# A change to a kernel

A Trainium2 kernel in raw Bass. Each change is traced through the code before it is run; then its result is given, and at the end why.

## The inputs

From the reference program:

~~~python
kernel_name = 'mk_gnn_preln_d2_gnn_r8_997d68'
~~~

The reference program's inputs, by name, type and shape:

~~~text
x: float32 [6250, 128]
src: int32 [100000]
dst: int32 [100000]
edge_attr_128: float32 [100000, 128]
L0_gnn_W1: float32 [2, 128, 128]
L0_gnn_b1: float32 [2, 128]
L0_gnn_gamma: float32 [2, 128]
L0_gnn_beta: float32 [2, 128]
L0_gnn_W2: float32 [2, 128, 128]
L0_gnn_b2: float32 [2, 128]
L1_gnn_w1a: float32 [128, 128]
L1_gnn_b1a: float32 [128]
L1_gnn_w1b: float32 [128, 128]
L1_gnn_b1b: float32 [128]
L1_gnn_eps1: float32 []
L1_gnn_w2a: float32 [128, 128]
L1_gnn_b2a: float32 [128]
L1_gnn_w2b: float32 [128, 128]
L1_gnn_b2b: float32 [128]
L1_gnn_eps2: float32 []
~~~

## The kernel

This version passes the check below. Parts that the changes do not touch are left out, as marked.

~~~python
from contextlib import ExitStack
from itertools import accumulate, groupby
from math import sqrt
import concourse.bass as bass
from concourse import mybir
ALU = mybir.AluOpType
ACT = mybir.ActivationFunctionType
AX_X = mybir.AxisListType.X
F32 = mybir.dt.float32
I32 = mybir.dt.int32
I16 = mybir.dt.int16
F16 = mybir.dt.float16
BF16 = mybir.dt.bfloat16
P = 128
NODES = 6250
EDGES = 100000
D = 128
EPP = 4
SUP = P * EPP
SUPERS = -(-EDGES // SUP)
TAIL_START = EDGES - SUP
OVERLAP = SUPERS * SUP - EDGES
SLOTS = 4
TURNS = SUPERS // SLOTS
HALVES = (range(0, 2), range(2, SLOTS))
WINDOWS = len(HALVES)
PAIRED = SUPERS // 2
WIN = 160
BLOCKS = -(-NODES // P)
# ... lines 30 to 33 left out
FIRST = P
SECOND = SUPERS - FIRST
# ... lines 36 to 39 left out
CW = 40
CB = BLOCKS * CW
CBANKS = -(-CB // 512)
IOTA = CB // 2
def unit_sizes():
    sizes, c = [], 0
    while c < CHUNKS:
        n = 1
        while n < 16 and c + n < CHUNKS:
            a, b = c * P / EDGES, (c + n + 1) * P / EDGES
            degree = EDGES / (NODES * (a + b))
            if NODES * (b * b - a * a) + 1 + 0.9 * sqrt((n + 1) * P) / degree > CW - 1:
# ... lines 52 to 56 left out
UNIT_SIZES = unit_sizes()
UNITS = len(UNIT_SIZES)
UNIT_END = list(accumulate(UNIT_SIZES))
UNIT_OF = [k for k, n in enumerate(UNIT_SIZES) for _ in range(n)]
# ... lines 61 to 64 left out
KEPT_TURNS = TURNS - SKIP
LEFT_PAIRS = KEPT_TURNS // 2
UPG = 12
KEPT = (LEFT_PAIRS + 1) * UPG
RING = 3
CELL_RING = 6
EDGE_TURNS = 2 * TURNS
RAW_TURNS = 2
RAW_CHUNKS = SLOTS * EPP
LAYER_UNITS = [min(range(UNITS), key=lambda k: abs(2 * UNIT_END[k] - CHUNKS)) + 1, UNITS]
LAYER_CHUNKS = [0] + [UNIT_END[k - 1] for k in LAYER_UNITS]
COUNT_TURNS = TURNS - 1 - RAW_TURNS
def turn_chunks(n):
    layer, k = divmod(n, TURNS)
    c0, c1 = LAYER_CHUNKS[layer], LAYER_CHUNKS[layer + 1]
    at = [c0 + (c1 - c0) * min(max(t - RAW_TURNS, 0), COUNT_TURNS) // COUNT_TURNS for t in (k, k + 1)]
    return range(at[0], at[1])
def slot_chunks(n, u):
    chunks = turn_chunks(n)
    return [c for i, c in enumerate(chunks) if 1 + i * (SLOTS - 1) // len(chunks) == u]
# ... lines 85 to 88 left out
MOST_CHUNKS = max(len(turn_chunks(n)) for n in range(EDGE_TURNS))
SPLIT = [(0, 13), (13, 25), (25, 37), (37, BLOCKS)]
HALF_B = SPLIT[1][1]
PARTS = 3
LN_EPS = 1e-5
BN_EPS = 1e-5
LAYERS = 4
assert SUPERS % SLOTS == 0 and OVERLAP % EPP == 0 and SECOND <= P
assert FIRST <= COUNTED < SUPERS and UNITS == KEPT and KEPT_TURNS % 2 == 1 and SKIP % 2 == 0
assert CB % 2 == 0 and IOTA <= 1024 and MOST_CHUNKS <= CELL_RING and EPP * D == 512
assert CBANKS == 4 and UPG * CW <= 512 and HALF_B * UPG >= CELL_RING * BLOCKS // 2
def group_blocks(g):
    return range(g * GB, min((g + 1) * GB, BLOCKS))
def group_cols(g):
    return g * GB * P, len(group_blocks(g)) * P
def real_cols(g):
    c0, n = group_cols(g)
    return min(n, NODES - c0)
def gnn_kernel(nc, x, src, dst, edge_attr, W1, b1, gamma, beta, W2, b2,
               w1a, b1a, w1b, b1b, eps1, w2a, b2a, w2b, b2b, eps2, out):
    with ExitStack() as ctx:
        ctx.enter_context(nc.allow_non_contiguous_dma(reason="columns of biases"))
        def sb(name, shape, dt=F32):
            return ctx.enter_context(nc.sbuf_tensor(name, shape, dt))
        def sem(name):
            return ctx.enter_context(nc.semaphore(name))
        count_store = nc.dram_tensor("count_store", [KEPT, P, CB], F16, kind="Internal").ap()
# ... lines 116 to 122 stand in the diff
        bias_first = sb("bias_first", [P, LAYERS])
        bias_second = sb("bias_second", [P, LAYERS])
        bn_gamma = sb("bn_gamma", [P, 2])
        bn_beta = sb("bn_beta", [P, 2])
# ... lines 127 to 154 left out
        reached_f = spare[:, PAIRED:PAIRED + BLOCKS]
        chunk_f = spare[:, SUP + 2 * SUPERS:SUP + 2 * SUPERS + 2 * CHUNKS].rearrange("o (m c) -> o m c", m=2)
        plan_f = sb("plan_f", [1, 4])
# ... lines 158 to 161 left out
        rows_x = sb("rows_x", [P, BLOCKS, D])
        rows_h = sb("rows_h", [P, BLOCKS, D])
        acc = sb("acc", [P, ACC])
        hid_rows = hid[:, :].rearrange("p (b d) -> p b d", d=D)
        ln_tmp = sb("ln_tmp", [P, 3, BLOCKS])
        ln_neg_mean = sb("ln_neg_mean", [P, BLOCKS])
        ln_var = sb("ln_var", [P, BLOCKS])
        ln_rstd = sb("ln_rstd", [P, BLOCKS])
# ... lines 170 to 175 left out
        idx = sb("idx", [P, 2, SLOTS, EPP], I32)
        xg = sb("xg", [P, 2, SLOTS, EPP, D])
        first_i = sb("first_i", [1, 2, WINDOWS], I32)
        hot = hid[:, 0:2 * SLOTS * EPP * WIN].rearrange("p (q u j w) -> p q u j w", q=2, u=SLOTS, j=EPP)
        late_hot = rows_h[:, :, :].rearrange("p b d -> p (b d)")[:, 0:2 * SLOTS * EPP * WIN].rearrange(
            "p (q c w) -> p q c w", q=2, w=WIN)
        cell_room = sb("cell_room", [P, max(UPG * HALF_B * CW, CELL_RING * CB)], F16)
        cells = cell_room[:, 0:CELL_RING * CB].rearrange("p (r c) -> p r c", c=CB)
        counts = [cell_room[:, 0:UPG * HALF_B * CW].rearrange("p (s c) -> p s c", s=UPG),
                  hid[:, :].bitcast(F16)[:, 0:UPG * (BLOCKS - HALF_B) * CW].rearrange("p (s c) -> p s c", s=UPG)]
        product = sb("product", [P, UPG, CW])
        count_out = sb("count_out", [P, 2, CB], F16)
        xp_room = sb("xp_room", [P, BLOCKS * PARTS * D], BF16)
        xp = xp_room[:, :].rearrange("p (b q d) -> p b q d", q=PARTS, d=D)
# ... lines 190 to 192 left out
        ln_stats = xp_room[:, LN0:LN0 + 12 * BLOCKS].bitcast(F32).rearrange("p (b k) -> p b k", k=6)
        RING0 = LN0 + 5 * D
        ea = xp_room[:, RING0:RING0 + 2 * RING * SLOTS * EPP * D].bitcast(F32).rearrange(
            "p (t u j d) -> p t u j d", t=RING, u=SLOTS, j=EPP)
        psG = ctx.enter_context(nc.psum_tensor("psG", [P, 4, 512], F32))
        psA = ctx.enter_context(nc.psum_tensor("psA", [P, 4, 512], F32))
        iota_bank = psG[:, 2, :].bitcast(I16)
        ea_stage = psG[:, 3, 0:EPP * D]
# ... lines 201 to 237 left out
        first_done = sem("first_done")
# ... lines 239 to 252 left out
        firsts_ready = [sem(f"firsts_ready{q}") for q in range(2)]
# ... lines 254 to 265 left out
        firsts_set = [sem(f"firsts_set{q}") for q in range(2)]
        hot_set = [sem(f"hot_set{q}") for q in range(2)]
        scattered = [sem(f"scattered{q}") for q in range(2)]
        window_added = sem("window_added")
        windows_opened = sem("windows_opened")
# ... lines 271 to 274 left out
        cells_used = sem("cells_used")
# ... lines 276 to 278 left out
        row_gathered = [[sem(f"row_gathered{q}_{h}") for h in range(WINDOWS)] for q in range(2)]
# ... lines 280 to 294 left out
        def load_rounds(eng):
            eng.wait_ge(rounds_ready, 1)
            return eng.value_load(plan_i[0:1, 0:1], min_val=1, max_val=BLOCKS)
        def load_plan(eng):
            eng.wait_ge(plan_ready, 2)
            return (eng.value_load(plan_i[0:1, 1:2], min_val=0, max_val=SKIP),
                    eng.value_load(plan_i[0:1, 2:3], min_val=LEFT_PAIRS, max_val=TURNS // 2),
                    eng.value_load(plan_i[0:1, 3:4], min_val=0, max_val=1))
        def uses_before(layer, q, pairs):
# ... lines 304 to 309 stand in the diff
            return (layer - 2) * (pairs * pair_adds(rounds) + rounds * WINDOWS + (2 * WINDOWS + UPG))
        block = ctx.enter_context(nc.Block())
        @block.sync
        def _(sp):
            def load_indices(arr, k, loaded):
                half = FIRST * SUP
                sp.dma_start(raw[:, k, :], arr[0:half].rearrange("(s e) -> s e", e=SUP)).then_inc(loaded, 16)
                sp.dma_start(raw[0:SECOND - 1, k + 1, :],
                             arr[half:half + (SECOND - 1) * SUP].rearrange("(s e) -> s e", e=SUP)).then_inc(loaded, 16)
                sp.dma_start(raw[SECOND - 1:SECOND, k + 1, :],
                             arr[TAIL_START:EDGES].rearrange("(s e) -> s e", s=1)).then_inc(loaded, 16)
            load_indices(src, 0, src_loaded)
            sp.wait_ge(pad_cleared, 1)
            for g in range(GROUPS):
                b0, nb = g * GB, len(group_blocks(g))
                if g < GROUPS - 1:
                    sp.dma_start(rows_x[:, b0:b0 + nb, :],
                                 x[b0 * P:(b0 + nb) * P, :].rearrange("(b p) d -> p b d", p=P)).then_inc(x_loaded[g], 16)
                else:
                    sp.dma_start(rows_x[0:LAST_BLOCK, b0, :], x[b0 * P:NODES, :]).then_inc(x_loaded[g], 16)
            load_indices(dst, 2, dst_loaded)
            for l in range(2):
                sp.dma_start(w_first[:, l, :], W1[l]).then_inc(params_loaded, 16)
                sp.dma_start(w_second[:, l, :], W2[l]).then_inc(params_loaded, 16)
                for dst_col, a in ((bias_first[:, l:l + 1], b1), (bias_second[:, l:l + 1], b2),
                                   (bn_gamma[:, l:l + 1], gamma), (bn_beta[:, l:l + 1], beta)):
                    sp.dma_start(dst_col, a[l:l + 1, :].rearrange("o d -> d o")).then_inc(params_loaded, 16)
            for k, a in enumerate((w1a, w1b, w2a, w2b)):
                sp.dma_start(w_rows[:, k, :], a).then_inc(params_loaded, 16)
            for dst_col, a in ((bias_first[:, 2:3], b1a), (bias_second[:, 2:3], b1b), (bias_first[:, 3:4], b2a)):
                sp.dma_start(dst_col, a.rearrange("(d o) -> d o", o=1)).then_inc(params_loaded, 16)
            sp.dma_start(bias_last[:, :], b2b.rearrange("(o d) -> o d", o=1).broadcast_to((P, D))).then_inc(params_loaded, 16)
            for k, a in enumerate((eps1, eps2)):
                sp.dma_start(eps_col[:, k:k + 1],
                             a.rearrange("(o e) -> o e", o=1).broadcast_to((P, 1))).then_inc(params_loaded, 16)
            def load_turn(n):
                k, t = n % TURNS, n % RING
                e0 = k * SLOTS * SUP
                most = SLOTS - 1
                sp.dma_start(ea[:, t, 0:most, :, :].rearrange("p u j d -> p u (j d)"),
# ... lines 350 to 352 left out
                sp.dma_start(ea[:, t, most, :, :].rearrange("p j d -> p (j d)"),
                             edge_attr[e1:e1 + SUP, :].rearrange("(p j) d -> p (j d)", j=EPP)
                             ).then_inc(ea_loaded[t], 16)
            def store_table(version):
                for g in range(GROUPS):
                    b0, nb = g * GB, len(group_blocks(g))
                    sp.wait_ge(rows_ready, version * LG + g + 1)
                    sp.dma_start(table_b[:, b0:b0 + nb, :], rows_h[:, b0:b0 + nb, :]).then_inc(table_written, 16)
            def edges(layer):
                for n in range(layer * TURNS, (layer + 1) * TURNS):
                    for k in units_in(turn_chunks(n)):
                        sp.wait_ge(count_evicted, k + 1)
                        sp.dma_start(count_store[k], count_out[:, k % 2, :]).then_inc(count_stored[k % 2], 16)
                    if n + RING < EDGE_TURNS:
                        sp.wait_ge(scattered[n % 2], sp.snap(rounds * (n // 2 + 1) + 1))
                        load_turn(n + RING)
            def load_half(layer, k, h):
                group = 0 if isinstance(k, int) else sp.snap(k * use).with_bounds(min_val=0, max_val=LEFT_PAIRS)
                n = sp.snap(k + groups_before(layer, pairs) + 1)
                b = (slice(0, HALF_B * CW), slice(HALF_B * CW, CB))[h]
                sp.wait_ge(counts_used[h], n)
                sp.dma_start(counts[h][:, :, :],
                             count_store[bass.DynSlice(group * UPG, UPG), :, b].rearrange("s p c -> p s c")
                             ).then_inc(counts_loaded[h], 16)
            def load_counts(layer):
                sp.wait_ge(parts_ready, (layer - 1) * NSPLIT)
                load_half(layer, 0, 1)
                with sp.Fori(0, pairs) as k:
# ... lines 381 to 385 left out
                load_turn(n)
            rounds = load_rounds(sp)
            edges(0)
            store_table(1)
            edges(1)
            skipped, pairs, use = load_plan(sp)
            sp.wait_ge(cells_used, CHUNKS)
            for h in range(2):
                sp.wait_ge(count_stored[h], 16 * len(range(h, UNITS, 2)))
            load_half(2, 0, 0)
            store_table(2)
            load_counts(2)
            load_half(3, 0, 0)
            store_table(3)
            load_counts(3)
            for g in range(GROUPS):
                b0, nb = g * GB, len(group_blocks(g))
                sp.wait_ge(rows_ready, LAYERS * LG + g + 1)
                if g < GROUPS - 1:
                    sp.dma_start(out[b0 * P:(b0 + nb) * P, :].rearrange("(b p) d -> p b d", p=P),
                                 rows_h[:, b0:b0 + nb, :]).then_inc(out_written, 16)
                else:
                    sp.dma_start(out[b0 * P:NODES, :], rows_h[0:LAST_BLOCK, b0, :]).then_inc(out_written, 16)
            sp.wait_ge(out_written, 16 * GROUPS)
        @block.gpsimd
        def _(pool):
            nc.gpsimd.memset(rows_x[:, BLOCKS - 1, :], 0.0).then_inc(pad_cleared, 1)
            nc.gpsimd.memset(acc[:, PADDED:ACC], 0.0).then_inc(consts_made, 1)
            nc.gpsimd.memset(small_eps[:, :], LN_EPS).then_inc(consts_made, 1)
            nc.gpsimd.memset(ident[:, :], 0.0).then_inc(consts_made, 1)
            pool.wait_ge(consts_made, 3)
# ... lines 417 to 423 stand in the diff
            for layer in range(2):
                if layer == 1:
                    pool.wait_ge(table_written, 16 * GROUPS * 2)
                for n in range(layer * TURNS, (layer + 1) * TURNS):
                    if n == RAW_TURNS:
                        pool.wait_ge(table_written, 16 * GROUPS)
                    for u in range(SLOTS):
# ... lines 431 to 433 left out
                        for j in range(EPP):
                            s = (n % TURNS) * SLOTS + u
# ... lines 436 to 439 left out
            rounds = load_rounds(pool)
            skipped, pairs, use = load_plan(pool)
            for layer in range(2, LAYERS):
                pool.wait_ge(table_written, 16 * GROUPS * (layer + 1))
                def turn(k, q):
                    m = pool.snap(k + uses_before(layer, q, pairs))
                    pool.wait_ge(idx_ready[q], pool.snap(k + groups_before(layer, pairs) + 1))
                    pool.wait_ge(reduced[q], pool.snap(m * rounds + 1))
                    pool.sem_inc(slots_opened, 1)
# ... lines 449 to 454 left out
                with pool.Fori(0, pairs) as k:
# ... lines 456 to 459 left out
        def _(act):
            act.sem_inc(products_out, 1)
            for half in range(2):
                rows = (FIRST, SECOND)[half]
                act.wait_ge(src_turned, half + 1)
                act.copy(src_all[:, half * FIRST:half * FIRST + rows, :].rearrange("p s j -> p j s"),
                         psG[:, half, :].rearrange("p (j s) -> p j s", j=EPP)[:, :, 0:rows]).then_inc(src_ready, 1)
# ... lines 467 to 483 left out
            def units_out(chunks):
                for k in units_in(chunks):
                    act.wait_ge(cells_used, UNIT_END[k])
# ... lines 487 to 490 left out
            def stage_attributes(i):
# ... lines 492 to 494 left out
                act.copy(ea_stage, ea[:, n % RING, u, :, :].rearrange("p j d -> p (j d)")).then_inc(ea_staged, 1)
# ... lines 496 to 525 left out
            def counted_edges(layer):
# ... lines 527 to 532 left out
                def product_out(k, adds):
                    g = act.snap(k + groups_before(layer, pairs))
                    act.wait_ge(counts_used[1], act.snap(g + 2))
                    act.wait_ge(added, act.snap(adds + 1))
# ... lines 537 to 594 left out
            for g in range(GROUPS):
                c0, w = group_cols(g)
                act.wait_ge(cols_turned, g + 1)
                act.copy(acc[:, c0:c0 + w], psG[:, g % 4, 0:w]).then_inc(cols_ready, 1)
            centre_raw(0)
            act.wait_ge(weights_turned, 1)
            for k in range(4):
                dst_w = (w_first, w_second)[k % 2]
                act.copy(dst_w[:, 2 + k // 2, :], psG[:, 1, k * P:(k + 1) * P]).then_inc(weights_ready, 1)
            centre_raw(1)
            act.wait_ge(params_loaded, PARAMS)
            for layer in range(LAYERS):
                if layer < 2:
                    edges(layer)
                else:
                    if layer == 2:
                        rounds = load_rounds(act)
# ... lines 612 to 619 left out
        def _(dve):
            steps = [0]
            def link(ins):
                steps[0] += 1
                ins.then_inc(vec, 1)
                dve.wait_ge(vec, steps[0])
            dve.sem_inc(added, 1)
            halves = ((0, FIRST), (1, SECOND))
            dve.wait_ge(src_loaded, 48)
            for h, rows in halves:
                nc.vector.tensor_copy(flt[0:rows, h, :], raw[0:rows, h, :]).then_inc(src_float, 1)
# ... lines 631 to 634 left out
            def norm_rows(q):
# ... lines 636 to 653 left out
                for g in range(GROUPS + LAG):
                    if g < GROUPS:
# ... lines 656 to 658 left out
                        nc.vector.tensor_tensor(rows_h[:, b0:b0 + nb, :], rows_h[:, b0:b0 + nb, :],
                                                ln_rstd[:, b0:b0 + nb].unsqueeze(2).broadcast_to((P, nb, D)),
                                                ALU.mult).then_inc(rows_ready, 1)
                    if q == 1 and g >= LAG:
                        c0, w = group_cols(g - LAG)
                        dve.wait_ge(cols_turned, LG + g - LAG + 1)
                        nc.vector.tensor_scalar(acc[:, c0:c0 + w], psG[:, (g - LAG) % 4, 0:w], one_eps[:, 0:1], None,
                                                ALU.mult).then_inc(cols_ready, 1)
            def raw_statistics(n):
# ... lines 668 to 672 left out
                link(last)
# ... lines 674 to 677 left out
                link(nc.vector.tensor_tensor(raw_tmp[:, 2, :], sq(0), sq(1), ALU.add))
                nc.vector.tensor_scalar(raw_neg_mean, raw_tmp[:, 0, :], -0.5, None, ALU.mult)
                link(nc.vector.scalar_tensor_tensor(out=raw_var, in0=raw_tmp[:, 1, :], scalar=0.25,
# ... lines 681 to 683 left out
            def raw_sums(n):
# ... lines 685 to 688 left out
                for u in range(SLOTS):
                    dve.wait_ge(raw_centred, n * SLOTS + u + 1)
                    for j in range(EPP):
                        c = u * EPP + j
                        last = nc.vector.scalar_tensor_tensor(
                            out=ea[:, n, u, j, :], in0=xg[:, n, u, j, :], scalar=raw_rstd[:, c:c + 1],
                            in1=ea[:, n, u, j, :], op0=ALU.mult, op1=ALU.add)
                    last.then_inc(summed, 1)
            def window_add(window, first, width):
                cols = acc[:, bass.DynSlice(first, width)]
                return nc.vector.tensor_tensor(cols, cols, window, ALU.add)
            def set_iota():
                words = IOTA // 2
                link(nc.vector.tensor_scalar(iota_bank.bitcast(I32)[:, 0:words], iota_c.bitcast(I32)[:, 0:words], 0, None,
                                             ALU.bitwise_or))
            def clear_windows(layer):
                if layer == 0:
                    dve.wait_ge(weights_ready, 4)
                dve.wait_ge(rows_ready, (layer + 1) * LG)
                nc.vector.memset(psG[:, 0:2, :], 0.0).then_inc(windows_cleared, 1)
# ... lines 709 to 728 stand in the diff
                loc = loc_all[:, super0:super0 + SLOTS, :].rearrange("p s j -> p (s j)")
                nc.vector.scalar_tensor_tensor(
                    out=hot[:, q, :, :, :].rearrange("p u j w -> p (u j) w"),
                    in0=loc.unsqueeze(2).broadcast_to((P, SLOTS * EPP, WIN)),
                    scalar=round_off[:, bass.DynSlice(r, 1)],
                    in1=iota_bank[:, 0:WIN].unsqueeze(1).broadcast_to((P, SLOTS * EPP, WIN)),
                    op0=ALU.subtract, op1=ALU.is_equal).then_inc(hot_set[q], 1)
            def chunk_rows(n):
                chunks = turn_chunks(n)
                if not chunks:
                    return
                slot = hots(n) % 2
                if n >= 2 and turn_chunks(n - 2):
                    dve.wait_ge(cells_used, turn_chunks(n - 2)[-1] + 1)
                elif hots(n) > 2:
                    dve.wait_ge(cells_used, [c for t in range(n - RAW_TURNS) for c in turn_chunks(t)][-1] + 1)
                nc.vector.tensor_tensor(
                    src_hot[:, slot, 0:len(chunks), :],
                    iota_bank[:, 0:P].unsqueeze(1).broadcast_to((P, len(chunks), P)),
                    src_lo_all[:, chunks[0]:chunks[-1] + 1].unsqueeze(2).broadcast_to((P, len(chunks), P)),
                    ALU.is_equal).then_inc(src_hot_ready, 1)
            def chunk_cells(c):
                if c >= CELL_RING:
                    dve.wait_ge(cells_used, c - CELL_RING + 1)
                for h in range(2):
                    nc.vector.tensor_scalar(cells[:, c % CELL_RING, h * IOTA:(h + 1) * IOTA], iota_bank[:, 0:IOTA],
                                            float(h * IOTA), cell_all[:, c:c + 1], ALU.add, ALU.is_equal
                                            ).then_inc(cells_ready, 1)
            def slot_sum(n, u):
                dve.wait_ge(ea_staged, (n - RAW_TURNS) * SLOTS + u + 1)
                dve.wait_ge(gathered[n % 2][u], 16 * EPP * (n // 2 + 1))
                nc.vector.tensor_tensor(ea[:, n % RING, u, :, :].rearrange("p j d -> p (j d)"), ea_stage,
                                        xg[:, n % 2, u, :, :].rearrange("p j d -> p (j d)"),
# ... lines 762 to 789 stand in the diff
                m = dve.snap((k + uses_before(layer, q, pairs)) * rounds)
                a = dve.snap(k * pair_adds(rounds) + q * (rounds * WINDOWS + UPG) + adds_before(layer, pairs, rounds))
# ... lines 792 to 798 stand in the diff
                    loc = loc_all[:, bass.DynSlice(super0, SLOTS), :].rearrange("p s j -> p (s j)")
                    nc.vector.scalar_tensor_tensor(
                        out=late_hot[:, q, :, :], in0=loc.unsqueeze(2).broadcast_to((P, SLOTS * EPP, WIN)),
                        scalar=round_off[:, bass.DynSlice(r, 1)],
                        in1=iota_bank[:, 0:WIN].unsqueeze(1).broadcast_to((P, SLOTS * EPP, WIN)),
                        op0=ALU.subtract, op1=ALU.is_equal).then_inc(hot_ready[q], 1)
            def add_units(layer, k, adds):
                group = dve.snap(k * use).with_bounds(min_val=0, max_val=LEFT_PAIRS)
                firsts = [dve.value_load(unit_i[0:1, bass.DynSlice(group * UPG + w, 1)],
                                         min_val=0, max_val=NODES) for w in range(UPG)]
                dve.wait_ge(products_out, dve.snap(k + (groups_before(layer, pairs) + 2)))
                for w, first in enumerate(firsts):
                    dve.wait_ge(added, dve.snap(adds + (w + 1)))
                    window_add(product[:, w, :], first, CW).then_inc(added, 1)
            def counted_edges(layer):
                dve.wait_ge(table_written, 16 * LG * (layer + 1))
                nc.vector.memset(psG[:, 0:2, :], 0.0).then_inc(windows_cleared, 1)
                nc.vector.memset(first_i[:, :, :], 0).then_inc(windows_cleared, 1)
                dve.wait_ge(windows_cleared, 2 * (layer + 1))
                set_iota()
                before = dve.snap(adds_before(layer, pairs, rounds) + 0 * rounds)
                late_windows(layer, 0, 0)
                with dve.Fori(0, pairs) as k:
                    add_units(layer, k, dve.snap(k * pair_adds(rounds) + rounds * WINDOWS + before))
                    late_windows(layer, k, 1)
# ... lines 824 to 832 stand in the diff
                        a, b = SPLIT[c]
                        dve.wait_ge(hi_ready, (layer - 2) * NSPLIT + c + 1)
                        nc.vector.scalar_tensor_tensor(out=hid_rows[:, a:b, :], in0=rows_h[:, a:b, :],
                                                       scalar=use_counts[:, 0:1], in1=xp[:, a:b, 0, :],
# ... lines 837 to 842 left out
            def mlp(layer):
# ... lines 844 to 859 left out
                if layer == 1:
                    for g in range(GROUPS + 1):
                        if g < GROUPS:
                            b0, nb = g * GB, len(group_blocks(g))
                            dve.wait_ge(rows_turned, layer * LG + g + 1)
                            nc.vector.tensor_tensor(rows_x[:, b0:b0 + nb, :], rows_x[:, b0:b0 + nb, :],
                                                    psG[:, g % 4, 0:nb * P].rearrange("p (b d) -> p b d", d=D), ALU.add
# ... lines 867 to 870 left out
                    link(last)
# ... lines 872 to 902 left out
            link(last)
            norm_rows(0)
            dve.wait_ge(dst_loaded, 48)
            for h, rows in halves:
                f = flt[0:rows, 2 + h, :]
                st = win_stat[0:rows, h, :]
                chunk = chunk_stat[0:rows, h, :]
                by_chunk = f.rearrange("p (j e) -> p j e", j=EPP)
                link(nc.vector.tensor_copy(f, raw[0:rows, 2 + h, :]))
                nc.vector.tensor_reduce(chunk[:, 0:EPP], by_chunk, AX_X, ALU.min)
                link(nc.vector.tensor_reduce(chunk[:, EPP:2 * EPP], by_chunk, AX_X, ALU.max))
                nc.vector.tensor_reduce(st[:, 0:1], chunk[:, 0:EPP], AX_X, ALU.min)
                link(nc.vector.tensor_reduce(st[:, 1:2], chunk[:, EPP:2 * EPP], AX_X, ALU.max))
# ... lines 916 to 918 left out
            for h, rows in halves:
                dve.wait_ge(loc_turned, h + 1)
                nc.vector.tensor_copy(loc_all[:, h * FIRST:h * FIRST + rows, :].rearrange("p s j -> p j s"),
                                      psG[:, 2 + h, :].rearrange("p (j s) -> p j s", j=EPP)[:, :, 0:rows]
# ... lines 923 to 925 left out
            link(nc.vector.tensor_copy(base_f[:, :], psA[0:1, 0, 0:SUPERS]))
            pair = lambda t, k, n: t[:, 0:2 * n].rearrange("o (u k) -> o u k", k=2)[:, :, k]
            nc.vector.tensor_tensor(pair_f[:, :], pair(base_f, 0, PAIRED), pair(base_f, 1, PAIRED), ALU.min)
            link(nc.vector.tensor_tensor(last_f[:, :], base_f[:, :], psA[0:1, 1, 0:SUPERS], ALU.add))
            link(nc.vector.tensor_tensor(pair_last_f[:, :], pair(last_f, 0, PAIRED), pair(last_f, 1, PAIRED), ALU.max))
            for k in range(2):
                nc.vector.tensor_tensor(pair(shift_f, k, PAIRED), pair(base_f, k, PAIRED), pair_f[:, :],
                                        ALU.subtract).then_inc(shift_ready, 1)
# ... lines 934 to 940 stand in the diff
            raw_statistics(1)
            by_super = chunk_f[:, :, :].rearrange("o m (s j) -> o m s j", j=EPP)
            for k, m, j, nj, bank, at in STAT_COLS:
                nc.vector.tensor_copy(by_super[:, m, :, j:j + nj],
# ... lines 945 to 953 left out
            for k0, nk, c0, m in UNIT_RUNS:
                nc.vector.tensor_copy(cell_shift_f[:, c0:c0 + nk * m].rearrange("o (u c) -> o u c", c=m),
                                      unit_f[:, 0, k0:k0 + nk].unsqueeze(2).broadcast_to((1, nk, m))).then_inc(unit_step, 1)
# ... lines 957 to 959 left out
            nc.vector.tensor_tensor(cell_shift_f.rearrange("o (s j) -> o s j", j=EPP),
                                    base_f[:, 0:COUNTED].unsqueeze(2).broadcast_to((1, COUNTED, EPP)),
                                    cell_shift_f.rearrange("o (s j) -> o s j", j=EPP), ALU.subtract).then_inc(cell_shift_ready, 1)
            link(nc.vector.tensor_reduce(plan_f[:, 2:3], unit_f[:, 2, :], AX_X, ALU.max))
            nc.vector.tensor_scalar(plan_f[:, 3:4], plan_f[:, 2:3], float(CW), None, ALU.is_lt).then_inc(flag_ready, 1)
            dve.wait_ge(flag_ready, 1)
            nc.vector.tensor_copy(plan_i[:, 3:4], plan_f[:, 3:4])
            nc.vector.tensor_scalar(plan_i[:, 1:2], plan_f[:, 3:4], float(SKIP), None, ALU.mult).then_inc(plan_ready, 1)
            nc.vector.tensor_scalar(plan_i[:, 2:3], plan_f[:, 3:4], -float(SKIP // 2), float(TURNS // 2), ALU.mult,
# ... lines 969 to 973 left out
            for h, rows in CHUNK_ROWS:
                bank, at = CHUNK_COLS[0][h]
                nc.vector.tensor_copy(src_c[:, h * FIRST:h * FIRST + rows, :].rearrange("p s j -> p j s"),
                                      psG[:, bank, at:at + EPP * rows].rearrange("p (j s) -> p j s", j=EPP)).then_inc(src_cells, 1)
# ... lines 978 to 982 left out
            for h, rows in CHUNK_ROWS:
                bank, at = CHUNK_COLS[1][h]
                part = slice(h * FIRST, h * FIRST + rows)
                nc.vector.scalar_tensor_tensor(
                    out=cell_all[:, :].rearrange("p (s j) -> p j s", j=EPP)[:, :, part],
                    in0=src_hi.rearrange("p s j -> p j s")[:, :, part], scalar=float(CW),
                    in1=psG[:, bank, at:at + EPP * rows].rearrange("p (j s) -> p j s", j=EPP),
# ... lines 990 to 1004 left out
            rounds = load_rounds(dve)
            for q in range(2):
                dve.sem_inc(firsts_set[q], 1)
                dve.sem_inc(firsts_ready[q], 1)
            dve.sem_inc(window_added, 1)
# ... lines 1010 to 1028 left out
        def _(pe):
            for q in range(2):
                pe.sem_inc(scattered[q], 1)
                pe.sem_inc(reduced[q], 1)
            for h in range(2):
                pe.sem_inc(counts_used[h], 1)
            pe.wait_ge(consts_made, 4)
            def turn_indices(tables, ready, bank0, done):
                for h, rows in ((0, FIRST), (1, SECOND)):
                    pe.wait_ge(ready, h + 1)
                    for j in range(EPP):
                        last = nc.tensor.transpose(psG[:, bank0 + h, j * P:j * P + rows],
                                                   flt[0:rows, tables + h, j::EPP], ident[0:rows, 0:rows])
# ... lines 1042 to 1044 left out
            def turn_rows(q):
                for g in range(GROUPS):
# ... lines 1047 to 1049 left out
                    for k, b in enumerate(group_blocks(g)):
                        last = nc.tensor.transpose(psG[:, g % 4, k * P:(k + 1) * P], rows_h[:, b, :], ident[:, :])
                    last.then_inc(cols_turned, 1)
            def build_counts(n):
                chunks = turn_chunks(n)
                for i, c in enumerate(chunks):
                    k = UNIT_OF[c]
                    first, end = UNIT_END[k] - UNIT_SIZES[k], UNIT_END[k]
                    if i == 0:
                        pe.wait_ge(src_hot_ready, hots(n))
                    if c == first and k > 0:
                        pe.wait_ge(count_evicted, k)
                    pe.wait_ge(cells_ready, 2 * (c + 1))
                    for bank in range(CBANKS):
                        c0 = bank * 512
                        w = min(512, CB - c0)
                        last = nc.tensor.matmul(psA[:, bank, 0:w], src_hot[:, hots(n) % 2, i, :],
                                                cells[:, c % CELL_RING, c0:c0 + w], start=(c == first), stop=(c == end - 1))
                    last.then_inc(cells_used, 1)
# ... lines 1069 to 1075 stand in the diff
                        for u in slots:
                            for j in range(EPP):
                                last = nc.tensor.matmul(
                                    psG[:, q, h * WIN:(h + 1) * WIN], ea[:, t, u, j, :], hot[:, q, u, j, :],
                                    start=(u == slots[0] and j == 0), stop=(u == slots[-1] and j == EPP - 1))
                    last.then_inc(scattered[q], 1)
            def edges(layer):
                for n in range(layer * TURNS, (layer + 1) * TURNS):
                    build_counts(n)
                    edge_windows(layer, n)
            def multiply_counts(layer, k, h):
                out_cols = psA[:, 0, 0:UPG * CW].rearrange("p (s c) -> p s c", s=UPG)
# ... lines 1088 to 1092 left out
                blocks = (range(0, HALF_B), range(HALF_B, BLOCKS))[h]
                for i, b in enumerate(blocks):
                    for part in range(PARTS):
                        last = nc.tensor.matmul(out_cols, xp[:, b, part, :], counts[h][:, :, i * CW:(i + 1) * CW],
                                                start=(b == 0 and part == 0), stop=(b == BLOCKS - 1 and part == PARTS - 1))
                last.then_inc(counts_used[h], 1)
            def late_windows(layer, k, q):
                uses = pe.snap(k + uses_before(layer, q, pairs))
                landed = pe.snap((uses + 1) * (16 * EPP * len(HALVES[0])))
                m = pe.snap(uses * rounds + 1)
                with pe.Fori(0, rounds) as r:
                    pe.wait_ge(hot_ready[q], pe.snap(m + r))
                    for h, slots in enumerate(HALVES):
                        pe.wait_ge(row_gathered[q][h], landed)
                        for u in slots:
                            for j in range(EPP):
                                last = nc.tensor.matmul(
                                    psG[:, q, h * WIN:(h + 1) * WIN], xg[:, q, u, j, :], late_hot[:, q, u * EPP + j, :],
                                    start=(u == slots[0] and j == 0), stop=(u == slots[-1] and j == EPP - 1))
                    last.then_inc(reduced[q], 1)
            def counted_edges(layer):
# ... lines 1114 to 1116 left out
                with pe.Fori(0, pairs) as k:
# ... lines 1118 to 1121 left out
            def mlp(layer):
                if layer < 2:
                    pe.wait_ge(window_added, pe.snap(rounds * ((layer + 1) * TURNS * WINDOWS) + ((layer + 1) * 2 * WINDOWS + 1)))
                    pe.wait_ge(count_evicted, LAYER_UNITS[layer])
                else:
                    pe.wait_ge(added, pe.snap(adds_before(layer + 1, pairs, rounds) + 1))
# ... lines 1128 to 1218 left out
            nc.tensor.matmul(psA[:, 2, 0:1], ones_row[0:1, :], plan_f[0:1, 3:4], start=True, stop=True).then_inc(flag_turned, 1)
            pe.wait_ge(weights_ready, 4)
            rounds = load_rounds(pe)
# ... lines 1222 to 1249 left out
~~~

## The check

Each version is built for the chip and then run in the instruction-level simulator with its race detector on. The run must end, and the outputs must be finite and agree with the reference within bounds. A version can fail by a data race, a semaphore race, a deadlock, NaN or inf, wrong values, a read of memory that it has not written, or a refusal by the build. The simulator fills memory that was never written with NaN and refuses most reads of bytes that still belong to an earlier tile.

## Change 1, to the kernel above

~~~diff
--- before.py
+++ after.py
@@ -116,7 +116,7 @@
         table = nc.dram_tensor("node_table", [PADDED, D], F32, kind="Internal").ap()
         ident = sb("ident", [P, P])
         iota_c = sb("iota_c", [P, IOTA], I16)
-        round_off = sb("round_off", [P, BLOCKS])
+        round_off = sb("round_off", [P, BLOCKS + 1])
         ones_row = sb("ones_row", [1, P])
         w_first = sb("w_first", [P, LAYERS, D])
         w_second = sb("w_second", [P, LAYERS, D])
@@ -304,6 +304,8 @@
             return (layer - 2) * (pairs + (1 - q))
         def groups_before(layer, pairs):
             return (layer - 2) * (pairs + 1)
+        def spare_sets(layer, q):
+            return 1 if layer == 1 and q == (TURNS - 1) % 2 else 0
         def pair_adds(rounds):
             return rounds * (2 * WINDOWS) + UPG
         def adds_before(layer, pairs, rounds):
@@ -417,7 +419,7 @@
             nc.gpsimd.affine_select(out=ident[:, :], in_=ident[:, :], compare_op=ALU.not_equal, fill=1.0,
                                     base=0, pattern=[[-1, P]], channel_multiplier=1).then_inc(consts_made, 1)
             nc.gpsimd.iota(iota_c[:, :], pattern=[[1, IOTA]], base=0, channel_multiplier=0).then_inc(more_consts, 1)
-            nc.gpsimd.iota(round_off[:, :], pattern=[[WIN, BLOCKS]], base=0, channel_multiplier=0,
+            nc.gpsimd.iota(round_off[:, :], pattern=[[WIN, BLOCKS + 1]], base=0, channel_multiplier=0,
                            allow_small_or_imprecise_dtypes=True).then_inc(more_consts, 1)
             nc.gpsimd.memset(ones_row[:, :], 1.0).then_inc(more_consts, 1)
             pool.wait_ge(src_ready, 2)
@@ -709,20 +711,23 @@
                 nc.vector.memset(first_i[:, :, :], 0).then_inc(windows_cleared, 1)
                 dve.wait_ge(windows_cleared, 2 * (layer + 1))
                 set_iota()
-            def add_windows(q, uses, adds):
+            def first_columns(q):
+                dve.sem_inc(windows_opened, 1)
+                return [dve.value_load(first_i[0:1, q, h:h + 1], min_val=0, max_val=NODES) for h in range(WINDOWS)]
+            def add_windows(layer, q, uses, adds):
+                dve.wait_ge(firsts_set[q], dve.snap(uses + (spare_sets(layer, q) + 1)))
+                firsts = first_columns(q)
                 dve.wait_ge(scattered[q], dve.snap(uses + 1))
-                dve.wait_ge(firsts_set[q], dve.snap(uses + 1))
-                dve.sem_inc(windows_opened, 1)
-                for h in range(WINDOWS):
-                    first = dve.value_load(first_i[0:1, q, h:h + 1], min_val=0, max_val=NODES)
+                for h, first in enumerate(firsts):
                     dve.wait_ge(window_added, dve.snap(adds + h + 1))
                     window_add(psG[:, q, h * WIN:(h + 1) * WIN], first, WIN).then_inc(window_added, 1)
             def windows_of(layer, n, r):
+                uses = dve.snap(rounds * (n // 2) + r)
+                add_windows(layer, n % 2, uses, dve.snap((rounds * n + r) * WINDOWS + layer * 2 * WINDOWS))
+                set_windows(n, r)
+            def set_windows(n, r):
                 q, super0 = n % 2, (n % TURNS) * SLOTS
                 pair0 = super0 // 2
-                uses = dve.snap(rounds * (n // 2) + r)
-                adds = dve.snap((rounds * n + r) * WINDOWS + layer * 2 * WINDOWS)
-                add_windows(q, uses, adds)
                 nc.vector.tensor_scalar(first_i[:, q, :], pair_f[:, pair0:pair0 + WINDOWS],
                                         round_off[0:1, bass.DynSlice(r, 1)], float(NODES),
                                         ALU.add, ALU.min).then_inc(firsts_set[q], 1)
@@ -762,28 +767,35 @@
                                         ALU.add).then_inc(summed, 1)
             def edges(layer):
                 clear_windows(layer)
-                for n in range(layer * TURNS, (layer + 1) * TURNS):
+                final = (layer + 1) * TURNS - 1
+                for n in range(layer * TURNS, final + 1):
                     chunk_rows(n)
+                    if n == final:
+                        windows_of(layer, n, dve.snap(rounds * 0))
                     for u in range(SLOTS):
                         for c in slot_chunks(n, u):
                             chunk_cells(c)
                         if n > RAW_TURNS:
                             slot_sum(n, u)
-                    with dve.Fori(0, rounds) as r:
-                        windows_of(layer, n, r)
+                    if n < final:
+                        with dve.Fori(0, rounds) as r:
+                            windows_of(layer, n, r)
                     if n == 0:
                         for u in range(SLOTS):
                             slot_sum(RAW_TURNS, u)
-                end = (layer + 1) * TURNS
-                for h, q in enumerate((end % 2, 1 - end % 2)):
-                    turns = (end + 1 - q) // 2
-                    add_windows(q, dve.snap(rounds * turns), dve.snap(rounds * (end * WINDOWS) + (2 * layer + h) * WINDOWS))
-            def add_late_windows(q, uses, adds):
+                q = 1 - final % 2
+                add_windows(layer, q, dve.snap(rounds * ((final + 2 - q) // 2)),
+                            dve.snap(rounds * (final * WINDOWS) + (2 * layer + 1) * WINDOWS))
+                with dve.Fori(0, rounds) as r:
+                    add_windows(layer, final % 2, dve.snap(rounds * (final // 2) + r + 1),
+                                dve.snap((rounds * final + r) * WINDOWS + (2 * layer + 2) * WINDOWS))
+                    set_windows(final, dve.snap(r + 1))
+            def late_columns(q, uses):
+                dve.wait_ge(firsts_ready[q], dve.snap(uses + 1))
+                return first_columns(q)
+            def add_late_windows(q, uses, adds, firsts):
                 dve.wait_ge(reduced[q], dve.snap(uses + 1))
-                dve.wait_ge(firsts_ready[q], dve.snap(uses + 1))
-                dve.sem_inc(windows_opened, 1)
-                for h in range(WINDOWS):
-                    first = dve.value_load(first_i[0:1, q, h:h + 1], min_val=0, max_val=NODES)
+                for h, first in enumerate(firsts):
                     dve.wait_ge(added, dve.snap(adds + (h + 1)))
                     window_add(psG[:, q, h * WIN:(h + 1) * WIN], first, WIN).then_inc(added, 1)
             def late_windows(layer, k, q):
@@ -792,7 +804,8 @@
                 super0 = dve.snap((2 * k + skipped + q) * SLOTS).with_bounds(min_val=0, max_val=SUPERS - SLOTS)
                 pair0 = dve.snap((2 * k + skipped + q) * WINDOWS).with_bounds(min_val=0, max_val=PAIRED - WINDOWS)
                 with dve.Fori(0, rounds) as r:
-                    add_late_windows(q, dve.snap(m + r), dve.snap(r * WINDOWS + a))
+                    uses = dve.snap(m + r)
+                    add_late_windows(q, uses, dve.snap(r * WINDOWS + a), late_columns(q, uses))
                     nc.vector.tensor_scalar(first_i[:, q, :], pair_f[:, bass.DynSlice(pair0, WINDOWS)],
                                             round_off[0:1, bass.DynSlice(r, 1)], float(NODES),
                                             ALU.add, ALU.min).then_inc(firsts_ready[q], 1)
@@ -824,9 +837,10 @@
                     late_windows(layer, k + 1, 0)
                 end = dve.snap(pairs * pair_adds(rounds) + rounds * WINDOWS + before)
                 uses = [dve.snap((pairs + (1 - q) + uses_before(layer, q, pairs)) * rounds) for q in range(2)]
-                add_late_windows(1, uses[1], end)
+                firsts = [late_columns(q, uses[q]) for q in range(2)]
+                add_late_windows(1, uses[1], end, firsts[1])
                 add_units(layer, pairs, dve.snap(end + WINDOWS))
-                add_late_windows(0, uses[0], dve.snap(end + (WINDOWS + UPG)))
+                add_late_windows(0, uses[0], dve.snap(end + (WINDOWS + UPG)), firsts[0])
             def split_features(layer):
                 for c in range(NSPLIT + 1):
                     if c < NSPLIT:
@@ -934,7 +948,7 @@
             link(nc.vector.tensor_tensor(pair_last_f[:, :], pair_last_f[:, :], pair_f[:, :], ALU.subtract))
             link(nc.vector.tensor_reduce(plan_f[:, 0:1], pair_last_f[:, :], AX_X, ALU.max))
             dve.wait_ge(more_consts, 3)
-            link(nc.vector.tensor_scalar(reached_f[:, :], round_off[0:1, :], plan_f[:, 0:1], None, ALU.is_le))
+            link(nc.vector.tensor_scalar(reached_f[:, :], round_off[0:1, 0:BLOCKS], plan_f[:, 0:1], None, ALU.is_le))
             link(nc.vector.tensor_reduce(plan_f[:, 1:2], reached_f[:, :], AX_X, ALU.add))
             nc.vector.tensor_copy(plan_i[:, 0:1], plan_f[:, 1:2]).then_inc(rounds_ready, 1)
             raw_sums(0)
@@ -1069,7 +1083,7 @@
             def edge_windows(layer, n):
                 q, t = n % 2, n % RING
                 with pe.Fori(0, rounds) as r:
-                    pe.wait_ge(hot_set[q], pe.snap(rounds * (n // 2) + r + 1))
+                    pe.wait_ge(hot_set[q], pe.snap(rounds * (n // 2) + r + (spare_sets(layer, q) + 1)))
                     pe.wait_ge(window_added, pe.snap((rounds * n + r) * WINDOWS + (layer * 2 * WINDOWS + WINDOWS + 1)))
                     for h, slots in enumerate(HALVES):
                         pe.wait_ge(msg_ready, n * WINDOWS + h + 1)
~~~

### Trace

1. The diff in order.
 - `round_off` grows from `[P, BLOCKS]` to `[P, BLOCKS + 1]`, four bytes more per partition.
 - `spare_sets(layer, q)` is new: 1 for layer 1 and q = (TURNS-1)%2, else 0.
 - The Pool `iota` fills BLOCKS+1 entries.
 - `add_windows` waits `firsts_set` with the spare offset, loads both columns, then waits `scattered`. `windows_of` is split, with `set_windows` writing `first_i` and `hot`.
 - `edges` on DVE handles the final turn apart: round 0 before its sums, then the other bank, then a loop of add followed by set(r+1).
 - `late_columns` hoists the column loads in the late layers.
 - `reached_f` reads `round_off[0:1, 0:BLOCKS]`.
 - PE's `hot_set` wait gains the spare offset.

2. Constants: SUPERS = 196, TURNS = 49, BLOCKS = 49, WINDOWS = 2. Layer 0 runs n = 0..48 (final 48, q = 0); layer 1 runs n = 49..97 (final 97, q = 1). So `spare_sets` is 1 only for layer 1, q = 0. R stands for `rounds`, 1 to 49.

3. Does `round_off` cover the new index? In the final loop r is at most R-1 = 48 and `set_windows(final, dve.snap(r + 1))` indexes at most 49. The tile has 50 entries, and the iota writes all 50 (last value 49*160 = 7840). `more_consts` is awaited at 3 before the printed plan read. `reached_f` is 49 wide and is matched by the `0:BLOCKS` slice. Closed.

4. Do the `firsts_set` counts agree? Each starts at 1. Layer 0, q = 0: turns 0,2..46 give 24R sets, the final turn gives 1 + R. The total is 1 + 25R + 1. First trip n = 0, r = 0: the wait is for 0 + 1, met by the initial increment. The final loop at r = 0 has uses = 24R+1 and waits for 24R+2; 1 + 24R + 1 has been reached. At r = R-1 it waits for 25R+1, reached by the set of the preceding trip. Layer 1, n = 50: uses = 25R, waits for 25R+2, exactly the total with the spare. For q = 1, n = 49: uses = 24R, waits for 24R+1, no spare. Both agree.

5. Does PE's `hot_set` wait agree? `hot_set` starts at 0. Layer 0 leaves 25R+1 in `hot_set[0]`, the last one without a reader. PE at n = 50, r = 0 waits for `rounds*25 + 0 + 2`, so it cannot pass on the spare set. At n = 49 it waits for 24R+1 on `hot_set[1]`. Correct.

6. Could the final turn deadlock? At n = 48 DVE runs `windows_of(0, 48, 0)`, waiting `scattered[0] >= 24R+1`, which PE reaches after turn 46. Turn 47's messages and hots were issued before. Then `slot_sum` for 48 follows; turn 48 has no chunks, so PE builds no counts in it. Next `add_windows(layer, 1, R*24, ...)` waits `scattered[1] >= 24R+1`, turn 47 done. The loop then waits `scattered[0] >= 24R+2`, that is PE's round 0 of turn 48, which needs hot 24R+1 and `window_added >= 96R+3`. Both were given by `windows_of`. No cycle is visible.

7. Does `window_added` stay in step? Before the final turn of layer 0 it is 1 + 96R; after `windows_of` 96R+3. The other bank waits for 96R+2+1 and goes to 96R+5. The loop at r = 0 waits for 96R+4+1 and goes to 96R+7. The last trip ends at 96R+5+2R = 98R+5. PE's `mlp(0)` waits for `rounds*(49*2) + 4 + 1` = 98R+5. Equal. In layer 1 the end value is 196R+9, also equal.

8. PE round 1 of turn 48 asks only `window_added >= 96R+5`, met before DVE has added round 0 of that same bank. Is psG bank 0 overwritten too early? PE also waits `hot_set[0] >= 24R+2`, and that increment belongs to the hot write issued after round 0's `window_add`. The Trainium skill (PSUM page) calls VectorE's queue strict FIFO, and the Vector page has the next operation start only once the pipe is empty except where it is not held. The kernel's own links on only the last of several operations rely on the same completion order. The hot rewrite itself follows the `scattered` wait. Closed by `hot_set`.

9. Late layers: `firsts = [late_columns(q, uses[q]) for q in range(2)]` waits `firsts_ready[q] >= uses+1`. These sets come from earlier DVE instructions in `late_windows`, and q = 0 has (pairs+1)*rounds of them per layer, as `uses[0]` says. Nothing printed rewrites `first_i` between the load and the adds. `add_units` loads 12 more columns while two stay live, a small growth in registers. Closed as far as the printed lines show.

10. The spare set is new work: on trip r = R-1, after the last `window_add`, DVE runs `set_windows(final, R)`. It writes `first_i[:, q, :]` and then `hot[:, q, ...]`, reading `iota_bank`. Who else may be touching these bytes? `hot` is `hid[:, 0:2*SLOTS*EPP*WIN]`, 5120 columns; q = 0 covers columns 0 to 2559. `iota_bank` is `psG[:, 2, :]`. `first_i` is next written by DVE's own memset in layer 1, after the mlp's linked operations, so that one is ordered.

11. What holds the mlp back from `hid` and psG bank 2? PE's printed gate is `pe.wait_ge(window_added, ... )` at 98R+5, and by step 7 that value is reached by the `window_add` before the spare set. The second gate is `count_evicted`, an ACT matter. Neither includes the spare `hot_set` or `firsts_set` increment. In the old code the last hot set came before PE's last scatter, hence before the final adds, so this same gate covered every hot write and every `iota_bank` read. Now a 16*160 = 2560-element write into `hid` per partition is in flight or not yet started when PE opens the mlp.

12. Does something later on DVE order it all the same? Any mlp step that waits for a new DVE instruction would come after the spare write. The mlp bodies on PE, ACT and DVE are left out, so which engine first writes `hid` is not printed. The need for `set_iota()` in every layer shows that psG bank 2 is overwritten between layers, and the `count_evicted` gate shows that PE writes psA in the mlp. If the hidden activations go from PSUM to `hid` through ACT, nothing printed orders ACT after the spare hot write: PE's gate was met earlier, and ACT would follow PE. The diff touches no wait in the mlp. The same opens in layer 1, where q = 1 covers columns 2560 to 5119.

13. Weighing: counts, bounds and liveness all close, so deadlock and semaphore faults are unlikely. The one access whose ordering the change drops is the unread spare write of `hot` inside `hid`, with its read of `iota_bank` in psG bank 2, against the mlp opened by `window_added` 98R+5. A left-out dependence of the mlp on DVE could save it; on the printed lines no semaphore does. The forecast is a data race on `hid` or on the psG bank at the end of layer 0, with a pass as the alternative.

Verdict before the run: it fails with a data race (chance of passing: 36 in 100).

### Result

The version failed with a data race.

~~~text
PsumBankConflict: PSUM bank conflict (core 0): PE WRITE(psG) and the earlier DVE READ(psG) both use PSUM bank 2, partitions 0-31, and nothing orders them: the earlier instruction is DVE instruction #1237 and engine PE is only synchronized with DVE instructions through #1235.
Prior Instruction I-13244 : DVE TensorScalarPtr out=[dt.float32@hid_set:[[6272, 128], [1, 2560]]] in=[dt.float32@loc_all_set+768:[[784, 128], [1, 16], [0, 160]], dt.float32@round_off_set:R[DVE_tmp_13242][[50, 128], [1, 1]], dt.int16@psG_set+2048:[[4096, 128], [0, 16], [1, 160]]] op0=AluOpType.subtract reverse0=False op1=AluOpType.is_equal reverse1=False apply_transpose=False is_tensor_scalar_addr=False is_scalar_tensor_tensor=True is_tensor_tensor_scan=False negate_second_output=False  update:S[hot_set0]++1
Current Instruction I-23664 :  PE Matmult out=[dt.float32@psG_set+1024:[[2048, 128], [1, 512]]] in=[dt.float32@acc_set+1024:[[6432, 128], [1, 512]], dt.float32@w_first_set:[[512, 128], [1, 128]]] start_tensor_calc=True stop_tensor_calc=True tile_size=(128, 128) tile_position=(0, 0)  update:S[first_done]++1
~~~

## Trying a fix

Step 11 found it: PE's mlp gate, 98R+5, covers DVE only through #1235; unread `hot` write #1237, updating `hot_set0`, still reads psG bank 2 under PE's Matmult. A repair must make PE count that final `hot_set` in both layers; PE is the first offender named.

~~~diff
--- before.py
+++ after.py
@@ -1137,4 +1137,6 @@
                 if layer < 2:
                     pe.wait_ge(window_added, pe.snap(rounds * ((layer + 1) * TURNS * WINDOWS) + ((layer + 1) * 2 * WINDOWS + 1)))
+                    final = (layer + 1) * TURNS - 1
+                    pe.wait_ge(hot_set[final % 2], pe.snap(rounds * (final // 2 + 1) + 1))
                     pe.wait_ge(count_evicted, LAYER_UNITS[layer])
                 else:
~~~

The new wait asks for 25R+1 on `hot_set[0]` in layer 0 and 49R+1 on `hot_set[1]` in layer 1, exactly the totals with the spare set. DVE reaches them without needing the mlp, so no deadlock should follow. ACT likely writes `hid` only after PE's matmuls and is then ordered too. The remaining risk is a left-out access to `hid` outside that chain, or a later fault in the hoisted column loads. Chance of passing: 85 in 100.

The patched version passed the check.

The run confirms that counting the final `hot_set` in PE's mlp gate satisfies the check in both layers; it was not run on a chip. The patch cures the fault: the bank read and the write into `hid` now finish before PE passes the gate. It gives up overlap of PE's mlp with the spare set, which is still computed unread. That ACT writes `hid` after PE was a guess at left-out lines. That a repair must make PE count the final `hot_set` was too strict: leaving out the unread set, with its counts adjusted, would remove the access as well.

## Why change 1 failed

The deciding rule comes from the PSUM page: accesses by two engines to one bank and quadrant must be ordered, reads included. A wait orders only the instructions whose increments it counts and the work that is itself ordered before those increments, on any engine; the spare set comes after the last counted one.

Before the change, the last hot write came before PE's last scatter, and the final adds came after it, so the unchanged gate covered every hot write and its read of the bank.

A chip would meet the fault if the two overlap: the PSUM page gives `PSUM_COLLISION` and status 1004 for a TensorE write against a VectorE read.

The trace in hindsight. Step 11 decided it and holds: the mlp gate omits the spare set's increments. Step 6 is too narrow: round 0 of turn 48 also waits for `msg_ready`; no run shown deadlocks there. Steps 10 and 11 named psG bank 2, and step 12 reasoned from `set_iota()` that it is overwritten between layers; which engine writes it in the mlp, and the path through ACT into `hid`, rested on left-out lines. The result settles the bank: PE writes it, in the layer 0 mlp. Recounted and holding: 25R+2 for `firsts_set[0]`, 25R+1 for `hot_set[0]`, 98R+5 and 196R+9 for `window_added`. Step 10's claim about linked mlp operations also rested on left-out lines. The second hazard named, the write into `hid`, is not shown by any run; in the patched version PE's wait counts that write too, and the check passes.

To carry over. When a loop is rotated so that its last trip prepares a set nobody reads, check that whatever in the next phase touches the same bytes or PSUM banks is ordered after that set's reads and writes, by the gate that releases the phase or by another wait.
